# A change to a kernel

A Trainium2 kernel in raw Bass. Each change is traced through the code before it is run; then its result is given, and at the end why.

## The inputs

From the reference program:

~~~python
kernel_name = 'mk_decoder_preln_d1_seqx_r4_db1b48'
~~~

The reference program's inputs, by name, type and shape:

~~~text
x: float32 [4, 1024, 256]
ctx_1024: float32 [4, 77, 256]
L0_attn_Wq: float32 [256, 256]
L0_attn_Wk: float32 [256, 256]
L0_attn_Wv: float32 [256, 256]
L0_attn_Wo: float32 [256, 256]
L0_ffn_W_exp: float32 [256, 1024]
L0_ffn_b_exp: float32 [1024]
L0_ffn_up_weights: float32 [10, 512, 2, 2]
L0_ffn_up_bias: float32 [1024]
L0_ffn_down_weights: float32 [10, 512, 2, 2]
L0_ffn_W_con: float32 [1024, 256]
L0_ffn_b_con: float32 [256]
L0_ffn_down_bias: float32 [256]
~~~

## The kernel

This version passes the check below. Parts that the changes do not touch are left out, as marked.

~~~python
from contextlib import ExitStack
import concourse.bass as bass
from concourse import mybir
F32 = mybir.dt.float32
BF16 = mybir.dt.bfloat16
ALU = mybir.AluOpType
ACT = mybir.ActivationFunctionType
AX = mybir.AxisListType
P = 128
B, L, D = 4, 1024, 256
NH, HD = 16, 16
S = 77
HID = 1024
KD = D // P
TT = L // P
HALF = 512
HT = HID // P
NG = 4
GH = NH // NG
PARTS = 3
Q_PART = [0, 0, 0, 1, 1, 2]
K_PART = [0, 1, 2, 0, 1, 0]
STACK = len(Q_PART) * HD
LN_EPS, Z_EPS = 1e-5, 1e-5
W_BLK = 16
CB = L // W_BLK
T = S + W_BLK - 1
BIG = 1e30
N_STAGE = 10
DC = D + 1
def attention_steps():
    return [(g, qc, kt) for g in range(NG) for qc in range(L // HALF) for kt in range((qc + 1) * HALF // P)]
def norm_units(kind, b):
    return ([("stats", kind, b, i) for i in range(4)] + [("variance", kind, b), ("rstd", kind, b)]
            + [("normal", kind, b, i) for i in range(4)])
def make_plan():
    ns = len(attention_steps())
    pace = 38
    front = lambda b: norm_units("x", b) + [("turn_x", b, i) for i in range(4)] + [("qk", b, i) for i in range(8)]
    back = lambda b: norm_units("student", b) + [("turn_s", b, i) for i in range(4)] + [("dist", b, i) for i in range(2)]
    values = lambda b: [("value", b, i) for i in range(TT // 2)]
    plan = [("context", b) for b in range(B)] + [("w_exp", i) for i in range(4)]
    plan += front(0) + values(0) + [("scores", 0, 0)]
    for b in range(B):
        fill = (back(b - 1) if b else []) + (front(b + 1) if b + 1 < B else [])
        done = 0
        for n in range(ns):
            if n + 1 < ns:
                plan.append(("scores", b, n + 1))
            plan.append(("products", b, n))
            upto = min(len(fill), max(0, (n - 1) * pace // (ns - 4)))
            plan += fill[done:upto]
            done = max(done, upto)
        assert done == len(fill)
        if b + 1 < B:
            plan += values(b + 1) + [("scores", b + 1, 0)]
        plan += [("wo", b, i) for i in range(TT // 2)]
    plan += back(B - 1)
    plan += [("w1", i) for i in range(4)] + [("warp",)]
    def ready(b):
        return ([("along", b, i) for i in range(TT // 2)] + norm_units("ffn", b)
                + [("turn_f", b, i) for i in range(4)])
    plan += ready(0)
    for b in range(B):
        plan += [("hidden", b, 0, m) for m in range(HT)]
        more = ready(b + 1) if b + 1 < B else []
        for m in range(HT):
            plan.append(("hidden", b, 1, m))
            plan += more[m * len(more) // HT:(m + 1) * len(more) // HT]
        plan += [("out", b, i) for i in range(TT // 2)]
    return plan
ITEM_KINDS = ("context", "w_exp", "turn_x", "qk", "value", "wo", "turn_s", "dist", "w1", "along", "turn_f", "out")
def layer(nc, x, ctx_in, Wq, Wk, Wv, Wo, W_exp, b_exp, up_w, up_b, down_w, W_con, b_con, down_b, out):
    steps = attention_steps()
    NS = len(steps)
    diag = [n for n, (g, qc, kt) in enumerate(steps) if kt * P >= qc * HALF]
    last_of = [n for n, (g, qc, kt) in enumerate(steps) if (kt + 1) * P == (qc + 1) * HALF]
    NO = len(last_of)
    def span(n):
        g, qc, kt = steps[n]
        q0 = max(qc * HALF, kt * P)
        return q0, (qc + 1) * HALF - q0
    plan = make_plan()
    item_of = {u: k for k, u in enumerate(u for u in plan if u[0] in ITEM_KINDS)}
    norm_of = {u[1:3]: k for k, u in enumerate(u for u in plan if u[0] == "variance")}
    def made(*unit):
        return item_of[unit] + 1
    def bank(*unit):
        return item_of[unit] % 2
    qk_dram = nc.dram_tensor("qk_parts", (B, 2, PARTS, D, L), BF16, kind="Internal").ap()
    dist_dram = nc.dram_tensor("dist", (B, S, L), F32, kind="Internal").ap()
    path_dram = nc.dram_tensor("path", (B, S, L), F32, kind="Internal").ap()
    mix_dram = nc.dram_tensor("mix", (HID, DC), F32, kind="Internal").ap()
    with ExitStack() as ctx:
        def sb(name, shape, dt=F32):
            return ctx.enter_context(nc.sbuf_tensor(name, shape, dt))
        def sem(name):
            return ctx.enter_context(nc.semaphore(name))
        X = sb("X", [P, B, TT, D])
        CTX = sb("CTX", [S, B, D])
        CTXT = sb("CTXT", [P, B, KD, S])
        AA = sb("AA", [S, B])
        IDENT = sb("IDENT", [P, P])
        ONES = sb("ONES", [P, S])
        MASK = sb("MASK", [P, P])
        WQKV = sb("WQKV", [P, KD, 3 * D])
        WOP = sb("WOP", [P, 2, D])
        BIAS = sb("BIAS", [P, D])
        BIAS2 = sb("BIAS2", [P, D])
        UPB = sb("UPB", [P, HT])
        BEFF = sb("BEFF", [P, HT])
        BEXP = sb("BEXP", [P, 8])
        ZT = sb("ZT", [P, HALF // 32])
        MIXA = sb("MIXA", [P, 8, DC])
        MIXT = sb("MIXT", [P, 4, DC])
        W1R = sb("W1R", [P, 8, DC])
        W2E = sb("W2E", [P, HT, DC])
        COEF = sb("COEF", [P, 2 * N_STAGE, 4, 4])
        STATS = sb("STATS", [P, TT, 6])
        MV = sb("MV", [P, TT, 2])
        VE = sb("VE", [P, TT])
        SD = sb("SD", [P, TT])
        RS = sb("RS", [P, TT])
        CORNER = sb("CORNER", [P, 1])
        START = sb("START", [P, 1])
        MIN2 = sb("MIN2", [P, CB])
        MOVE = sb("MOVE", [P, CB + 1])
        ENTER = sb("ENTER", [P, CB])
        XN = sb("XN", [P, TT, D])
        XNT = sb("XNT", [P, KD, L])
        ARENA = sb("ARENA", [P, ARENA_WORDS])
        at = [0]
        def view(words, dt=F32):
            a = ARENA[:, at[0]:at[0] + words]
            at[0] += words
            assert at[0] <= ARENA_WORDS, at[0]
            return a if dt == F32 else a.bitcast(dt)
        QP = view(2 * 2 * PARTS * L // 2, BF16).rearrange("p (m s c t) -> p m s c t", m=2, s=2, c=PARTS)
        at[0] = 0
        SNT = view(KD * L).rearrange("p (k t) -> p k t", k=KD)
        SQT = view(KD * L).rearrange("p (k t) -> p k t", k=KD)
        DSQ = view(L)
        DN = view(L)
        QST = view(2 * GH * L // 2, BF16).rearrange("p (u j t) -> p u j t", u=2, j=GH)
        KST = view(2 * GH * L // 2, BF16).rearrange("p (u j t) -> p u j t", u=2, j=GH)
        V1 = view(TT * NH * 32).rearrange("p (t h e) -> p t h e", t=TT, h=NH)
        A = view(2 * GH * HALF).rearrange("p (u j q) -> p u j q", u=2, j=GH)
        ONT = view(2 * L).rearrange("p (g t) -> p g t", g=2)
        TR = view(HALF).rearrange("p (t e) -> p t e", e=32)
        TB = view(2 * HALF).rearrange("p (q t e) -> p q t e", q=2, e=32)
        R1 = view(HALF)
        WE = A
        at[0] = 0
        DSK = view(T * CB).rearrange("p (t c) -> p t c", t=T)
        at[0] = 0
        PATH = view((T + 1) * (CB + 1)).rearrange("p (t c) -> p t c", t=T + 1)
        RSK = view((T + 1) * (CB + 1)).rearrange("p (t c) -> p t c", t=T + 1)
        LEFT_BACK = view(T * (CB + 1)).rearrange("p (t c) -> p t c", t=T)
        LEFT = LEFT_BACK[:, ::-1, ::-1]
        CODE_BACK = view((T + 1) * (CB + 1)).rearrange("p (t c) -> p t c", t=T + 1)
        CODE = CODE_BACK[:, ::-1]
        M2 = DSK
        UPM = CODE[:, 0:T, 0:CB]
        at[0] = 0
        HGE = view(2 * HT * HALF).rearrange("p (u m t) -> p u m t", u=2, m=HT)
        OUTB = view(2 * 2 * D).rearrange("p (u t d) -> p u t d", u=2, t=2)
        XFT = [XNT, view(KD * L).rearrange("p (k t) -> p k t", k=KD)]
        XB = view(TT * D).rearrange("p (t d) -> p t d", t=TT)
        PT = view(B * L)[0:S].rearrange("p (b t) -> p b t", b=B)
        W1E = MIXA.rearrange("p r d -> p (r d)")[:, 0:KD * HID].rearrange("p (k h) -> p k h", k=KD)
        psS = ctx.enter_context(nc.psum_tensor("psS", [P, 2, 2, HALF], F32))
        psO = ctx.enter_context(nc.psum_tensor("psO", [P, 2, HALF], F32))
        psW = ctx.enter_context(nc.psum_tensor("psW", [P, 2, HALF], F32))
        s_const = sem("s_const")
# ... lines 175 to 180 left out
        s_ready = sem("s_ready")
# ... lines 182 to 198 left out
        s_dist_out = sem("s_dist_out")
        s_dsk0 = sem("s_dsk0")
        s_dsk_in = sem("s_dsk_in")
        s_pre = sem("s_pre")
        s_row = sem("s_row")
        s_move = sem("s_move")
        s_enter = sem("s_enter")
        s_mark = sem("s_mark")
        s_path_out = sem("s_path_out")
        s_pt_in = sem("s_pt_in")
# ... lines 209 to 213 left out
        LAYOUT = {"A": (P, 1), "C": (16, 8), "D": (2, 64), "B": (1, P)}
        UP = [("A", [0, 1, 2]), ("C", [3, 4, 5]), ("D", [6, 7, 8]), ("B", [9])]
        DOWN = [(name, list(reversed(stages))) for name, stages in reversed(UP)]
        LOWBIT = {"A": 0, "C": 3, "D": 6, "B": 7}
        def pieces(name, dram, n):
            hi, lo = LAYOUT[name]
            if lo == 1:
                return [(0, P, dram.rearrange("(p r) c -> p r c", r=n))]
            v = dram.rearrange("(h r l) c -> h l r c", h=hi, r=n)
            return [(h * lo, lo, v[h]) for h in range(hi)]
        block = ctx.enter_context(nc.Block())
        @block.sync
        def _(sp):
# ... lines 227 to 238 left out
            def parts_out(b, m):
                for i in range(2):
                    sp.wait_ge(s_split, b * 8 + 4 * m + 2 * i + 2)
                    dst = qk_dram[b, i].rearrange("c (m p) t -> m p c t", m=2)[m]
                    sp.dma_start(dst, QP[:, m, i]).then_inc(s_parts_out, 16)
                sp.wait_ge(s_parts_out, b * 64 + 32 * (m + 1))
            def stack_in(b, g):
                if b * NG + g >= 2:
                    sp.wait_ge(s_qk, (b * NG + g - 1) * 2 * NS // NG)
                for slot in range(len(Q_PART)):
                    rows = slice(slot * HD, (slot + 1) * HD)
                    for i, (dst, part) in enumerate(((QST, Q_PART), (KST, K_PART))):
                        src = qk_dram[b, i, part[slot]].rearrange("(g j d) t -> g d j t", g=NG, j=GH)[g]
                        sp.dma_start(dst[rows, g % 2], src).then_inc(s_stack[g % 2], 16)
            def dist_out(b):
                sp.wait_ge(s_dn, b * 2 + 2)
                sp.dma_start(dist_dram[b], DN[0:S]).then_inc(s_dist_out, 16)
# ... lines 256 to 259 left out
            for b in range(B):
                stack_in(b, 2)
                if b:
# ... lines 263 to 269 left out
            sp.wait_ge(s_dsk0, 1)
            sp.wait_ge(s_dist_out, 16 * B)
            dist_v = dist_dram.rearrange("b i (w c) -> w b i c", w=W_BLK)
            for w in range(W_BLK):
                sp.dma_start(DSK[w:w + 97:32, w:w + S], dist_v[w]).then_inc(s_dsk_in, 16)
            sp.wait_ge(s_mark, T + 1)
            path_v = path_dram.rearrange("b i (w c) -> w b i c", w=W_BLK)
            for w in range(W_BLK):
                sp.dma_start(path_v[w], PATH[w:w + 97:32, w:w + S, 0:CB]).then_inc(s_path_out, 16)
            sp.wait_ge(s_path_out, 16 * W_BLK)
            sp.dma_start(PT, path_dram.rearrange("b i t -> i b t")).then_inc(s_pt_in, 16)
# ... lines 281 to 287 left out
        def _(pool):
            n_const = [0]
            def const(ins):
                ins.then_inc(s_const, 1)
                n_const[0] += 1
# ... lines 293 to 296 left out
            const(pool.memset(CORNER[:], BIG))
# ... lines 298 to 312 left out
            def load(dst, src):
                pool.dma_start(dst, src).then_inc(s_mix_dma, 16)
                n_dma[0] += 16
            def loaded():
                pool.wait_ge(s_mix_dma, n_dma[0])
            def mixed():
                pool.wait_ge(s_mix, n_mix[0])
            def mix(ins):
                ins.then_inc(s_mix, 1)
                n_mix[0] += 1
            for u, (plan, w) in enumerate(((UP, up_w), (DOWN, down_w))):
                for name, stages in plan:
# ... lines 325 to 343 left out
                        def halves(t):
                            return t[:, :, 0:width].rearrange("p (a x c) d -> p x a c d", x=2, c=c_n)
# ... lines 346 to 373 left out
        @block.scalar
        def _(act):
            for u in plan:
                kind = u[0]
                if kind == "variance":
                    act.wait_ge(s_var, norm_of[u[1:]] + 1)
                    nc.scalar.activation(SD[:], VE[:], ACT.Sqrt).then_inc(s_sd, 1)
                elif kind == "qk":
                    _, b, i = u
                    m, s, h = i // 4, (i // 2) % 2, i % 2
                    if i == 0 and b >= 2:
                        act.wait_ge(s_dist_out, 16 * (b - 1))
                    act.wait_ge(s_ready, made(*u))
                    nc.scalar.activation(QP[:, m, s, 0, h * HALF:(h + 1) * HALF], psW[:, bank(*u)], ACT.Copy,
                                         scale=0.25 if s == 0 else 1.0).then_inc(s_part1, 1)
                elif kind == "scores":
                    _, b, n = u
                    q0, N = span(n)
                    G = b * NS + n
                    for a in range(2):
                        act.wait_ge(s_qk, 2 * G + a + 1)
                        if G >= 2 and a == 0:
                            act.wait_ge(s_av, G - 1)
                        nc.scalar.activation(A[:, G % 2, 2 * a:2 * a + 2, 0:N], psS[:, a, :, 0:N],
                                             ACT.Square).then_inc(s_sq, 1)
                elif kind == "turn_s":
                    _, b, i = u
                    h, k = i // 2, i % 2
                    act.wait_ge(s_free, made(*u))
                    nc.scalar.activation(SQT[:, k, h * HALF:(h + 1) * HALF], SNT[:, k, h * HALF:(h + 1) * HALF],
                                         ACT.Square).then_inc(s_sqt, 1)
                elif kind == "dist":
                    _, b, h = u
                    act.wait_ge(s_free, made(*u))
                    nc.scalar.activation(DN[0:S, h * HALF:(h + 1) * HALF], DSQ[0:S, h * HALF:(h + 1) * HALF],
                                         ACT.Sqrt).then_inc(s_dn, 1)
                elif kind == "hidden":
                    _, b, h, m = u
                    n = h * HT + m
                    if m == 0 and b:
                        act.wait_ge(s_ready, made("out", b - 1, 2 * h + 1))
                    act.wait_ge(s_hid, b * 2 * HT + n + 1)
                    nc.scalar.activation(HGE[:, h, m], psS[:, (n % 4) // 2, n % 2], ACT.Gelu,
                                         bias=BEFF[:, m:m + 1]).then_inc(s_gelu, 1)
        @block.vector
        def _(dve):
            n_vec = [0]
            def vec(ins):
                ins.then_inc(s_vec, 1)
                n_vec[0] += 1
            def settled():
                dve.wait_ge(s_vec, n_vec[0])
# ... lines 426 to 433 left out
            def mask(b, n):
                dve.wait_ge(s_sq, 2 * (b * NS + n) + 2)
                blk = A[:, (b * NS + n) % 2, :, 0:P]
                nc.vector.tensor_tensor(out=blk, in0=blk, in1=MASK[:].unsqueeze(1).to_broadcast([P, GH, P]),
                                        op=ALU.mult).then_inc(s_mask, 1)
            def heads_out(b, n):
                g, qc, kt = steps[n]
                o = b * NO + last_of.index(n)
                dve.wait_ge(s_av, b * NS + n + 1)
                nc.vector.transpose(TR.rearrange("p t e -> p (t e)"), psO[:, o % 2]).then_inc(s_o_read, 1)
                dve.wait_ge(s_o_read, o + 1)
                vec(nc.vector.tensor_scalar(ZT[:], TR[:, :, HD], Z_EPS, None, ALU.add))
                settled()
                vec(nc.vector.reciprocal(ZT[:], ZT[:]))
                settled()
                vec(nc.vector.tensor_tensor(out=TB[:, qc, :, HD * (g % 2):HD * (g % 2 + 1)], in0=TR[:, :, 0:HD],
                                            in1=ZT[:].unsqueeze(2).to_broadcast([P, HALF // 32, HD]), op=ALU.mult))
                settled()
                if g % 2:
                    nc.vector.transpose(ONT[:, g // 2, qc * HALF:(qc + 1) * HALF],
                                        TB[:, qc].rearrange("p t e -> p (t e)")).then_inc(s_ont, 1)
            def forward():
                for t in range(T):
                    dve.wait_ge(s_row, t + 1)
                    above, row = RSK[:, t], RSK[:, t + 1]
                    nc.vector.tensor_tensor(out=MIN2[:], in0=above[:, 1:CB + 1], in1=above[:, 0:CB], op=ALU.min).then_inc(s_pre, 1)
                    nc.vector.stream_shuffle(row[:, 0:1], above[:, CB:CB + 1], FROM_LEFT).then_inc(s_pre, 1)
                    dve.wait_ge(s_pre, 2 * t + 2)
                    nc.vector.tensor_tensor_scan(row[:, 1:CB + 1], MIN2[:], DSK[:, t], row[:, 0:1],
                                                 ALU.min, ALU.add).then_inc(s_row, 1)
                dve.wait_ge(s_row, T + 1)
            def moves():
                up, dg = RSK[:, 0:T, 1:CB + 1], RSK[:, 0:T, 0:CB]
                vec(nc.vector.tensor_tensor(out=M2, in0=up, in1=dg, op=ALU.min))
                vec(nc.vector.tensor_tensor(out=UPM, in0=up, in1=dg, op=ALU.is_lt))
                vec(nc.vector.memset(CODE[:, T], 1.0))
                vec(nc.vector.memset(CODE[:, 0:T, CB], 0.0))
                vec(nc.vector.memset(LEFT[:, :, CB], 0.0))
                settled()
                vec(nc.vector.tensor_scalar(UPM, UPM, -2.0, 1.0, ALU.mult, ALU.add))
                vec(nc.vector.tensor_tensor(out=LEFT[:, :, 0:CB], in0=M2, in1=RSK[:, 1:T + 1, 0:CB], op=ALU.is_gt))
                settled()
                vec(nc.vector.scalar_tensor_tensor(out=CODE[:, 0:T, 0:CB], in0=LEFT[:, :, 0:CB], scalar=0.0, in1=UPM,
                                                   op0=ALU.is_equal, op1=ALU.mult))
                vec(nc.vector.memset(PATH[:, T], 0.0))
                settled()
                nc.vector.tensor_copy(PATH[:, T, CB:CB + 1], START[:]).then_inc(s_mark, 1)
                vec(nc.vector.stream_shuffle(LEFT[:, 0:T - 1, CB], LEFT[:, 1:T, 0], FROM_RIGHT))
                vec(nc.vector.stream_shuffle(CODE[:, 0:T - 1, CB], CODE[:, 1:T, 0], FROM_RIGHT))
                settled()
            def backward():
                for s in range(T):
                    t = T - 1 - s
                    below, row = PATH[:, t + 1], PATH[:, t]
                    dve.wait_ge(s_mark, s + 1)
                    nc.vector.tensor_tensor(out=MOVE[:], in0=below, in1=CODE[:, t + 1], op=ALU.mult).then_inc(s_move, 1)
                    nc.vector.stream_shuffle(row[:, CB:CB + 1], below[:, 0:1], FROM_RIGHT).then_inc(s_enter, 1)
                    dve.wait_ge(s_move, s + 1)
                    nc.vector.scalar_tensor_tensor(out=ENTER[:], in0=MOVE[:, 0:CB], scalar=-1.0, in1=MOVE[:, 1:CB + 1],
                                                   op0=ALU.is_equal, op1=ALU.max).then_inc(s_enter, 1)
                    dve.wait_ge(s_enter, 2 * s + 2)
                    nc.vector.tensor_tensor_scan(row[:, 0:CB][:, ::-1], LEFT_BACK[:, s, 0:CB], ENTER[:, ::-1],
                                                 row[:, CB:CB + 1], ALU.mult, ALU.add).then_inc(s_mark, 1)
            for u in plan:
# ... lines 498 to 529 left out
                elif kind == "normal":
                    _, what, b, i = u
                    for t in (2 * i, 2 * i + 1):
                        ins = nc.vector.tensor_scalar(XN[:, t], X[:, b, t], MV[:, t, 0:1], RS[:, t:t + 1],
                                                      ALU.subtract, ALU.mult)
                    ins.then_inc(s_xn, 1)
                elif kind in ("turn_x", "turn_s", "turn_f"):
# ... lines 537 to 540 left out
                    dst = {"turn_x": XNT, "turn_s": SNT, "turn_f": XFT[b % 2]}[kind]
# ... lines 542 to 574 left out
                elif kind == "dist":
                    _, b, h = u
                    nc.vector.tensor_scalar(DSQ[0:S, h * HALF:(h + 1) * HALF], got[0:S], AA[:, b:b + 1], 0.0,
                                            ALU.add, ALU.max).then_inc(s_free, 1)
                    if u == ("dist", B - 1, 1):
                        dve.wait_ge(s_dist_out, 16 * B)
                        nc.vector.memset(DSK, 0.0).then_inc(s_dsk0, 1)
                        vec(nc.vector.memset(RSK[:, 0], BIG))
                        settled()
                        nc.vector.tensor_copy(RSK[:, 0, 0:1], CORNER[:]).then_inc(s_row, 1)
# ... lines 585 to 587 left out
                elif kind == "warp":
                    vec(nc.vector.tensor_tensor(out=BEFF[:], in0=UPB[:], in1=W1R[:, :, D], op=ALU.add))
                    dve.wait_ge(s_dsk_in, 16 * W_BLK)
                    forward()
                    moves()
                    backward()
# ... lines 594 to 606 left out
        def _(pe):
# ... lines 608 to 611 left out
            def scores(b, n):
                g, qc, kt = steps[n]
                q0, N = span(n)
                G = b * NS + n
# ... lines 616 to 624 left out
            def products(b, n):
                g, qc, kt = steps[n]
                q0, N = span(n)
                G = b * NS + n
# ... lines 629 to 641 left out
            for u in plan:
                kind = u[0]
                if kind in ITEM_KINDS:
                    if item_of[u] >= 2:
                        pe.wait_ge(s_free, item_of[u] - 1)
                    W = psW[:, bank(*u)]
# ... lines 648 to 657 left out
                elif kind in ("turn_x", "turn_s", "turn_f"):
# ... lines 659 to 662 left out
                    for t in range(4):
                        ins = nc.tensor.transpose(W[:, t * P:(t + 1) * P], XN[:, 4 * h + t, k * P:(k + 1) * P], IDENT[:])
# ... lines 665 to 693 left out
                elif kind == "dist":
# ... lines 695 to 697 left out
                    for k in range(KD):
# ... lines 699 to 709 left out
                elif kind == "along":
                    _, b, i = u
                    if b == 0 and i == 0:
                        pe.wait_ge(s_pt_in, 16)
                    for j in range(2):
                        t = 2 * i + j
                        ins = nc.tensor.matmul(W[:, j * D:(j + 1) * D], PT[:, b, t * P:(t + 1) * P], CTX[:, b],
# ... lines 717 to 739 left out
N_CONST = 5 + 2 + 2 * B
ARENA_WORDS = 27300
N_MIX = 1 + 2 * N_STAGE * 6
N_MIX_DMA = 16 * (2 * (3 * 1 + 3 * 16 + 3 * 2 + 1) + 1 + 2 * ((1 + 16) + (16 + 2) + (2 + 1)) + 1 + 2)
FROM_LEFT = [W_BLK] + list(range(W_BLK - 1)) + list(range(W_BLK, 32))
FROM_RIGHT = list(range(1, 32)) + [31]
_INS = ['x', 'ctx_1024', 'L0_attn_Wq', 'L0_attn_Wk', 'L0_attn_Wv', 'L0_attn_Wo', 'L0_ffn_W_exp', 'L0_ffn_b_exp',
        'L0_ffn_up_weights', 'L0_ffn_up_bias', 'L0_ffn_down_weights', 'L0_ffn_W_con', 'L0_ffn_b_con', 'L0_ffn_down_bias']
def kernel(**inputs):
# ... lines 749 to 753 left out
    for name in _INS:
        a = np.ascontiguousarray(inputs[name])
        arrays[f"in_{name}"] = a
        args.append(nc.dram_tensor(f"in_{name}", a.shape, mybir.dt.from_np(a.dtype), kind="ExternalInput").ap())
    args.append(nc.dram_tensor("out_0", (B, L, D), F32, kind="ExternalOutput").ap())
# ... lines 759 to 762 left out
~~~

## The check

Each version is built for the chip and then run in the instruction-level simulator with its race detector on. The run must end, and the outputs must be finite and agree with the reference within bounds. A version can fail by a data race, a semaphore race, a deadlock, NaN or inf, wrong values, a read of memory that it has not written, or a refusal by the build. The simulator fills memory that was never written with NaN and refuses most reads of bytes that still belong to an earlier tile.

## Change 1, to the kernel above

~~~diff
--- before.py
+++ after.py
@@ -28,47 +28,51 @@
 BIG = 1e30
 N_STAGE = 10
 DC = D + 1
+PASS = [slice(0, 96), slice(96, 128)]
+CH, GRP, RING = 23, 4, 8
+CP = CB + 2
 def attention_steps():
     return [(g, qc, kt) for g in range(NG) for qc in range(L // HALF) for kt in range((qc + 1) * HALF // P)]
 def norm_units(kind, b):
     return ([("stats", kind, b, i) for i in range(4)] + [("variance", kind, b), ("rstd", kind, b)]
             + [("normal", kind, b, i) for i in range(4)])
+def spread(parts, fill):
+    plan = []
+    for n, units in enumerate(parts):
+        plan += units + fill[n * len(fill) // len(parts):(n + 1) * len(fill) // len(parts)]
+    return plan
 def make_plan():
     ns = len(attention_steps())
-    pace = 38
     front = lambda b: norm_units("x", b) + [("turn_x", b, i) for i in range(4)] + [("qk", b, i) for i in range(8)]
     back = lambda b: norm_units("student", b) + [("turn_s", b, i) for i in range(4)] + [("dist", b, i) for i in range(2)]
     values = lambda b: [("value", b, i) for i in range(TT // 2)]
+    warp = lambda p: ([("warp_start", p)] + [("forward", p, t) for t in range(T)] + [("moves", p)]
+                      + [("backward", p, t) for t in reversed(range(T))])
+    ready = lambda b: ([("along", b, i) for i in range(TT // 2)] + norm_units("ffn", b)
+                       + [("turn_f", b, i) for i in range(4)])
     plan = [("context", b) for b in range(B)] + [("w_exp", i) for i in range(4)]
     plan += front(0) + values(0) + [("scores", 0, 0)]
     for b in range(B):
-        fill = (back(b - 1) if b else []) + (front(b + 1) if b + 1 < B else [])
-        done = 0
-        for n in range(ns):
-            if n + 1 < ns:
-                plan.append(("scores", b, n + 1))
-            plan.append(("products", b, n))
-            upto = min(len(fill), max(0, (n - 1) * pace // (ns - 4)))
-            plan += fill[done:upto]
-            done = max(done, upto)
-        assert done == len(fill)
+        steps = [([("scores", b, n + 1)] if n + 1 < ns else []) + [("products", b, n)] for n in range(ns)]
         if b + 1 < B:
-            plan += values(b + 1) + [("scores", b + 1, 0)]
-        plan += [("wo", b, i) for i in range(TT // 2)]
-    plan += back(B - 1)
-    plan += [("w1", i) for i in range(4)] + [("warp",)]
-    def ready(b):
-        return ([("along", b, i) for i in range(TT // 2)] + norm_units("ffn", b)
-                + [("turn_f", b, i) for i in range(4)])
+            plan += steps[0] + spread(steps[1:-3], (back(b - 1) if b else []) + front(b + 1))
+            plan += sum(steps[-3:], []) + values(b + 1) + [("scores", b + 1, 0)] + [("wo", b, i) for i in range(TT // 2)]
+        else:
+            plan += steps[0] + spread(steps[1:9], back(b - 1))
+            rest = steps[9:] + [[("wo", b, i)] for i in range(TT // 2)] + [[u] for u in back(b)]
+            rest.insert(4, [("w1", i) for i in range(4)] + [("bias",)])
+            plan += spread(rest, warp(0))
     plan += ready(0)
+    parts = []
     for b in range(B):
-        plan += [("hidden", b, 0, m) for m in range(HT)]
+        parts += [[("hidden", b, 0, m)] for m in range(HT)]
         more = ready(b + 1) if b + 1 < B else []
         for m in range(HT):
-            plan.append(("hidden", b, 1, m))
-            plan += more[m * len(more) // HT:(m + 1) * len(more) // HT]
-        plan += [("out", b, i) for i in range(TT // 2)]
-    return plan
+            parts.append([("hidden", b, 1, m)] + more[m * len(more) // HT:(m + 1) * len(more) // HT])
+            if (b, m) == (B - 2, 0):
+                warped = len(parts) - 1
+        parts += [[("out", b, i)] for i in range(TT // 2)]
+    return plan + spread(parts[:warped], warp(1)) + sum(parts[warped:], [])
 ITEM_KINDS = ("context", "w_exp", "turn_x", "qk", "value", "wo", "turn_s", "dist", "w1", "along", "turn_f", "out")
 def layer(nc, x, ctx_in, Wq, Wk, Wv, Wo, W_exp, b_exp, up_w, up_b, down_w, W_con, b_con, down_b, out):
     steps = attention_steps()
@@ -88,8 +92,12 @@
     def bank(*unit):
         return item_of[unit] % 2
     qk_dram = nc.dram_tensor("qk_parts", (B, 2, PARTS, D, L), BF16, kind="Internal").ap()
-    dist_dram = nc.dram_tensor("dist", (B, S, L), F32, kind="Internal").ap()
-    path_dram = nc.dram_tensor("path", (B, S, L), F32, kind="Internal").ap()
+    dist_dram = nc.dram_tensor("dist", (B, W_BLK * (T + 1) * CB), F32, kind="Internal").ap()
+    path_dram = nc.dram_tensor("path", (B, W_BLK * (T + 1) * CB), BF16, kind="Internal").ap()
+    def by_step(dram, b):
+        return dram[b, 0:W_BLK * T * CB].rearrange("(w t c) -> w t c", w=W_BLK, t=T)
+    def by_row(dram, b):
+        return dram[b].rearrange("(w t c) -> t w c", w=W_BLK, t=T + 1)[0:S]
     mix_dram = nc.dram_tensor("mix", (HID, DC), F32, kind="Internal").ap()
     with ExitStack() as ctx:
         def sb(name, shape, dt=F32):
@@ -123,11 +131,12 @@
         RS = sb("RS", [P, TT])
         CORNER = sb("CORNER", [P, 1])
         START = sb("START", [P, 1])
-        MIN2 = sb("MIN2", [P, CB])
-        MOVE = sb("MOVE", [P, CB + 1])
-        ENTER = sb("ENTER", [P, CB])
-        XN = sb("XN", [P, TT, D])
-        XNT = sb("XNT", [P, KD, L])
+        MOVE = sb("MOVE", [P, CB + 1], BF16)
+        ENTER = sb("ENTER", [P, CB], BF16)
+        FIRST = sb("FIRST", [P, CB + 1], BF16)
+        XX = sb("XX", [P, TT * D + KD * L])
+        XN = XX[:, 0:TT * D].rearrange("p (t d) -> p t d", t=TT)
+        XNT = XX[:, TT * D:TT * D + KD * L].rearrange("p (k t) -> p k t", k=KD)
         ARENA = sb("ARENA", [P, ARENA_WORDS])
         at = [0]
         def view(words, dt=F32):
@@ -135,12 +144,22 @@
             at[0] += words
             assert at[0] <= ARENA_WORDS, at[0]
             return a if dt == F32 else a.bitcast(dt)
+        def view_back():
+            return (view(KD * L).rearrange("p (k t) -> p k t", k=KD), view(KD * L).rearrange("p (k t) -> p k t", k=KD),
+                    view(L), view(L))
         QP = view(2 * 2 * PARTS * L // 2, BF16).rearrange("p (m s c t) -> p m s c t", m=2, s=2, c=PARTS)
         at[0] = 0
-        SNT = view(KD * L).rearrange("p (k t) -> p k t", k=KD)
-        SQT = view(KD * L).rearrange("p (k t) -> p k t", k=KD)
-        DSQ = view(L)
-        DN = view(L)
+        BACK = [view_back()] * (B - 1)
+        R1 = ARENA[:, at[0]:at[0] + HALF]
+        ROWS = view((RING + 1) * (CB + 1)).rearrange("p (t c) -> p t c", t=RING + 1)
+        MINS = view(RING * CB).rearrange("p (t c) -> p t c", t=RING)
+        UPM = view(GRP * CB // 2, BF16).rearrange("p (t c) -> p t c", t=GRP)
+        warp_end = at[0]
+        at[0] = 0
+        DSK = view(2 * CH * CB).rearrange("p (u t c) -> p u t c", u=2, t=CH)
+        CODE = view((T + 1) * CP // 2, BF16).rearrange("p (t c) -> p t c", t=T + 1)
+        LEFT0 = XX[:, 0:T * CP // 2].bitcast(BF16).rearrange("p (t c) -> p t c", t=T)
+        at[0] = warp_end
         QST = view(2 * GH * L // 2, BF16).rearrange("p (u j t) -> p u j t", u=2, j=GH)
         KST = view(2 * GH * L // 2, BF16).rearrange("p (u j t) -> p u j t", u=2, j=GH)
         V1 = view(TT * NH * 32).rearrange("p (t h e) -> p t h e", t=TT, h=NH)
@@ -148,25 +167,18 @@
         ONT = view(2 * L).rearrange("p (g t) -> p g t", g=2)
         TR = view(HALF).rearrange("p (t e) -> p t e", e=32)
         TB = view(2 * HALF).rearrange("p (q t e) -> p q t e", q=2, e=32)
-        R1 = view(HALF)
+        ZERO = TB.rearrange("p q t e -> p (q t e)")[:, 0:W_BLK * (T + 1) * CB // P]
         WE = A
-        at[0] = 0
-        DSK = view(T * CB).rearrange("p (t c) -> p t c", t=T)
-        at[0] = 0
-        PATH = view((T + 1) * (CB + 1)).rearrange("p (t c) -> p t c", t=T + 1)
-        RSK = view((T + 1) * (CB + 1)).rearrange("p (t c) -> p t c", t=T + 1)
-        LEFT_BACK = view(T * (CB + 1)).rearrange("p (t c) -> p t c", t=T)
-        LEFT = LEFT_BACK[:, ::-1, ::-1]
-        CODE_BACK = view((T + 1) * (CB + 1)).rearrange("p (t c) -> p t c", t=T + 1)
-        CODE = CODE_BACK[:, ::-1]
-        M2 = DSK
-        UPM = CODE[:, 0:T, 0:CB]
-        at[0] = 0
+        at[0] = warp_end
+        BACK = BACK + [view_back()]
+        XN_LAST = view(TT * D).rearrange("p (t d) -> p t d", t=TT)
+        at[0] = warp_end
+        LEFT = [LEFT0, view(T * CP // 2, BF16).rearrange("p (t c) -> p t c", t=T)]
         HGE = view(2 * HT * HALF).rearrange("p (u m t) -> p u m t", u=2, m=HT)
         OUTB = view(2 * 2 * D).rearrange("p (u t d) -> p u t d", u=2, t=2)
         XFT = [XNT, view(KD * L).rearrange("p (k t) -> p k t", k=KD)]
         XB = view(TT * D).rearrange("p (t d) -> p t d", t=TT)
-        PT = view(B * L)[0:S].rearrange("p (b t) -> p b t", b=B)
+        PT = view(3 * L)[0:S].rearrange("p (b t) -> p b t", b=3)
         W1E = MIXA.rearrange("p r d -> p (r d)")[:, 0:KD * HID].rearrange("p (k h) -> p k h", k=KD)
         psS = ctx.enter_context(nc.psum_tensor("psS", [P, 2, 2, HALF], F32))
         psO = ctx.enter_context(nc.psum_tensor("psO", [P, 2, HALF], F32))
@@ -197,7 +209,11 @@
         s_sqt = sem("s_sqt")
         s_dn = sem("s_dn")
         s_dist_out = sem("s_dist_out")
+        s_zero = sem("s_zero")
         s_dsk0 = sem("s_dsk0")
+        s_ring = sem("s_ring")
+        s_kind = sem("s_kind")
+        s_moves = sem("s_moves")
         s_dsk_in = sem("s_dsk_in")
         s_pre = sem("s_pre")
         s_row = sem("s_row")
@@ -252,14 +268,21 @@
                         sp.dma_start(dst[rows, g % 2], src).then_inc(s_stack[g % 2], 16)
             def dist_out(b):
                 sp.wait_ge(s_dn, b * 2 + 2)
-                sp.dma_start(dist_dram[b], DN[0:S]).then_inc(s_dist_out, 16)
+                if b == 0:
+                    sp.wait_ge(s_zero, 16 * B)
+                sp.dma_start(by_row(dist_dram, b), BACK[b][3][0:S].rearrange("p (w c) -> p w c", w=W_BLK)).then_inc(s_dist_out, 16)
+            sp.wait_ge(s_const, N_CONST)
+            for b in range(B):
+                sp.dma_start(dist_dram[b].rearrange("(p n) -> p n", p=P), ZERO).then_inc(s_zero, 16)
             parts_out(0, 0)
             stack_in(0, 0)
             stack_in(0, 1)
             parts_out(0, 1)
             for b in range(B):
+                if b == B - 1:
+                    dist_out(b - 1)
                 stack_in(b, 2)
-                if b:
+                if 0 < b < B - 1:
                     dist_out(b - 1)
                 stack_in(b, 3)
                 if b + 1 < B:
@@ -267,17 +290,6 @@
                         parts_out(b + 1, m)
                         stack_in(b + 1, m)
             dist_out(B - 1)
-            sp.wait_ge(s_dsk0, 1)
-            sp.wait_ge(s_dist_out, 16 * B)
-            dist_v = dist_dram.rearrange("b i (w c) -> w b i c", w=W_BLK)
-            for w in range(W_BLK):
-                sp.dma_start(DSK[w:w + 97:32, w:w + S], dist_v[w]).then_inc(s_dsk_in, 16)
-            sp.wait_ge(s_mark, T + 1)
-            path_v = path_dram.rearrange("b i (w c) -> w b i c", w=W_BLK)
-            for w in range(W_BLK):
-                sp.dma_start(path_v[w], PATH[w:w + 97:32, w:w + S, 0:CB]).then_inc(s_path_out, 16)
-            sp.wait_ge(s_path_out, 16 * W_BLK)
-            sp.dma_start(PT, path_dram.rearrange("b i t -> i b t")).then_inc(s_pt_in, 16)
             for b in range(B):
                 for i in range(TT // 2):
                     sp.wait_ge(s_free, made("out", b, i))
@@ -294,6 +306,7 @@
             const(pool.memset(MASK[:], 1.0))
             const(pool.memset(ONES[:], 1.0))
             const(pool.memset(START[:], 0.0))
+            const(pool.memset(ZERO, 0.0))
             const(pool.memset(CORNER[:], BIG))
             pool.wait_ge(s_const, n_const[0])
             const(pool.affine_select(out=IDENT[:], in_=IDENT[:], compare_op=ALU.not_equal, fill=1.0, base=0,
@@ -320,8 +333,8 @@
             def mix(ins):
                 ins.then_inc(s_mix, 1)
                 n_mix[0] += 1
-            for u, (plan, w) in enumerate(((UP, up_w), (DOWN, down_w))):
-                for name, stages in plan:
+            for u, (groups, w) in enumerate(((UP, up_w), (DOWN, down_w))):
+                for name, stages in groups:
                     for st in stages:
                         for p0, n, src in pieces(name, w[st].rearrange("q o i -> q (o i)"), 4):
                             load(COEF[p0:p0 + n, u * N_STAGE + st], src)
@@ -371,6 +384,33 @@
                 load(W2E[p0:p0 + n, :, 0:D], v)
             loaded()
             assert (n_mix[0], n_dma[0]) == (N_MIX, N_MIX_DMA), (n_mix, n_dma)
+            def distances(p, k):
+                for b in SEQS[p]:
+                    pool.dma_start(DSK[32 * b:32 * b + W_BLK, k % 2],
+                                   by_step(dist_dram, b)[:, k * CH:(k + 1) * CH]).then_inc(s_dsk_in, 16)
+            for u in plan:
+                if u[0] == "warp_start":
+                    p = u[1]
+                    pool.wait_ge(s_dist_out, 16 * (SEQS[p][-1] + 1))
+                    if p == 0:
+                        pool.memset(DSK, 0.0).then_inc(s_dsk0, 1)
+                        pool.wait_ge(s_dsk0, 1)
+                    for k in range(2):
+                        distances(p, k)
+                elif u[0] == "forward" and u[2] and u[2] % CH == 0 and u[2] // CH + 1 < T // CH:
+                    _, p, t = u
+                    pool.wait_ge(s_row, p * (T + 1) + t + 1)
+                    distances(p, t // CH + 1)
+                elif u[0] == "backward" and u[2] == 0:
+                    p = u[1]
+                    pool.wait_ge(s_mark, (p + 1) * (T + 1))
+                    for b in SEQS[p]:
+                        pool.dma_start(by_step(path_dram, b), CODE[32 * b:32 * b + W_BLK, 1:T + 1, 0:CB]).then_inc(s_path_out, 16)
+                    pool.wait_ge(s_path_out, 16 * (SEQS[p][-1] + 1))
+                    for b in SEQS[p]:
+                        if b >= 3:
+                            pool.wait_ge(s_ready, made("along", b - 3, TT // 2 - 1))
+                        pool.dma_start(PT[:, b % 3].rearrange("p (w c) -> p w c", w=W_BLK), by_row(path_dram, b)).then_inc(s_pt_in, 16)
         @block.scalar
         def _(act):
             for u in plan:
@@ -400,16 +440,20 @@
                     _, b, i = u
                     h, k = i // 2, i % 2
                     act.wait_ge(s_free, made(*u))
+                    SNT, SQT = BACK[b][0:2]
                     nc.scalar.activation(SQT[:, k, h * HALF:(h + 1) * HALF], SNT[:, k, h * HALF:(h + 1) * HALF],
                                          ACT.Square).then_inc(s_sqt, 1)
                 elif kind == "dist":
                     _, b, h = u
                     act.wait_ge(s_free, made(*u))
+                    DSQ, DN = BACK[b][2:4]
                     nc.scalar.activation(DN[0:S, h * HALF:(h + 1) * HALF], DSQ[0:S, h * HALF:(h + 1) * HALF],
                                          ACT.Sqrt).then_inc(s_dn, 1)
                 elif kind == "hidden":
                     _, b, h, m = u
                     n = h * HT + m
+                    if m == 0 and b == 0:
+                        act.wait_ge(s_dist_out, 16 * B)
                     if m == 0 and b:
                         act.wait_ge(s_ready, made("out", b - 1, 2 * h + 1))
                     act.wait_ge(s_hid, b * 2 * HT + n + 1)
@@ -439,6 +483,8 @@
             def heads_out(b, n):
                 g, qc, kt = steps[n]
                 o = b * NO + last_of.index(n)
+                if (b, n) == (0, last_of[0]):
+                    dve.wait_ge(s_zero, 16 * B)
                 dve.wait_ge(s_av, b * NS + n + 1)
                 nc.vector.transpose(TR.rearrange("p t e -> p (t e)"), psO[:, o % 2]).then_inc(s_o_read, 1)
                 dve.wait_ge(s_o_read, o + 1)
@@ -452,48 +498,68 @@
                 if g % 2:
                     nc.vector.transpose(ONT[:, g // 2, qc * HALF:(qc + 1) * HALF],
                                         TB[:, qc].rearrange("p t e -> p (t e)")).then_inc(s_ont, 1)
-            def forward():
-                for t in range(T):
-                    dve.wait_ge(s_row, t + 1)
-                    above, row = RSK[:, t], RSK[:, t + 1]
-                    nc.vector.tensor_tensor(out=MIN2[:], in0=above[:, 1:CB + 1], in1=above[:, 0:CB], op=ALU.min).then_inc(s_pre, 1)
-                    nc.vector.stream_shuffle(row[:, 0:1], above[:, CB:CB + 1], FROM_LEFT).then_inc(s_pre, 1)
-                    dve.wait_ge(s_pre, 2 * t + 2)
-                    nc.vector.tensor_tensor_scan(row[:, 1:CB + 1], MIN2[:], DSK[:, t], row[:, 0:1],
-                                                 ALU.min, ALU.add).then_inc(s_row, 1)
-                dve.wait_ge(s_row, T + 1)
-            def moves():
-                up, dg = RSK[:, 0:T, 1:CB + 1], RSK[:, 0:T, 0:CB]
-                vec(nc.vector.tensor_tensor(out=M2, in0=up, in1=dg, op=ALU.min))
-                vec(nc.vector.tensor_tensor(out=UPM, in0=up, in1=dg, op=ALU.is_lt))
-                vec(nc.vector.memset(CODE[:, T], 1.0))
-                vec(nc.vector.memset(CODE[:, 0:T, CB], 0.0))
-                vec(nc.vector.memset(LEFT[:, :, CB], 0.0))
+            def warp_start(p):
+                q = PASS[p]
+                vec(nc.vector.memset(ROWS[q, 0], BIG))
+                vec(nc.vector.memset(FIRST[q], 0.0))
                 settled()
-                vec(nc.vector.tensor_scalar(UPM, UPM, -2.0, 1.0, ALU.mult, ALU.add))
-                vec(nc.vector.tensor_tensor(out=LEFT[:, :, 0:CB], in0=M2, in1=RSK[:, 1:T + 1, 0:CB], op=ALU.is_gt))
+                vec(nc.vector.tensor_copy(FIRST[q, CB:CB + 1], START[q]))
+                nc.vector.tensor_copy(ROWS[q, 0, 0:1], CORNER[q]).then_inc(s_row, 1)
+            def find_moves(p, g, part):
+                q, r, rows = PASS[p], g * GRP % RING, slice(g * GRP, (g + 1) * GRP)
+                if part == 0:
+                    if g and r == 0:
+                        nc.vector.tensor_copy(ROWS[q, 0], ROWS[q, RING]).then_inc(s_ring, 1)
+                        dve.wait_ge(s_ring, p * N_WRAP + g * GRP // RING)
+                    nc.vector.tensor_tensor(out=UPM[q], in0=ROWS[q, r:r + GRP, 1:CB + 1], in1=ROWS[q, r:r + GRP, 0:CB],
+                                            op=ALU.is_lt).then_inc(s_kind, 1)
+                elif part == 1:
+                    nc.vector.tensor_tensor(out=LEFT[p][q, rows, 0:CB], in0=MINS[q, r:r + GRP],
+                                            in1=ROWS[q, r + 1:r + GRP + 1, 1:CB + 1], op=ALU.is_gt).then_inc(s_kind, 1)
+                elif part == 2:
+                    dve.wait_ge(s_kind, 2 * (p * (T // GRP) + g + 1))
+                    nc.vector.scalar_tensor_tensor(out=CODE[q, rows, 0:CB], in0=UPM[q], scalar=-2.0, in1=LEFT[p][q, rows, 0:CB],
+                                                   op0=ALU.mult, op1=ALU.subtract).then_inc(s_moves, 1)
+            def forward(p, t):
+                q, n = PASS[p], p * T + t
+                above = ROWS[q, (t - 1) % RING + 1 if t else 0]
+                row, least = ROWS[q, t % RING + 1], MINS[q, t % RING]
+                if t % CH == 0:
+                    dve.wait_ge(s_dsk_in, 16 * sum(len(SEQS[i]) * (t // CH + 1 if i == p else T // CH) for i in range(p + 1)))
+                dve.wait_ge(s_row, p * (T + 1) + t + 1)
+                nc.vector.tensor_tensor(out=least, in0=above[:, 1:CB + 1], in1=above[:, 0:CB], op=ALU.min).then_inc(s_pre, 1)
+                nc.vector.stream_shuffle(row[:, 0:1], above[:, CB:CB + 1], FROM_LEFT).then_inc(s_pre, 1)
+                dve.wait_ge(s_pre, 2 * n + 2)
+                nc.vector.tensor_tensor_scan(row[:, 1:CB + 1], least, DSK[q, t // CH % 2, t % CH], row[:, 0:1],
+                                             ALU.min, ALU.add).then_inc(s_row, 1)
+                if t >= GRP:
+                    find_moves(p, t // GRP - 1, t % GRP)
+            def moves(p):
+                q = PASS[p]
+                dve.wait_ge(s_row, (p + 1) * (T + 1))
+                for part in range(3):
+                    find_moves(p, T // GRP - 1, part)
+                dve.wait_ge(s_moves, (p + 1) * (T // GRP))
+                vec(nc.vector.memset(CODE[q, T], 0.0))
+                vec(nc.vector.memset(CODE[q, T - 1, CB:CB + 1], 0.0))
+                vec(nc.vector.memset(LEFT[p][q, T - 1, CB:CB + 1], 0.0))
+                vec(nc.vector.stream_shuffle(LEFT[p][q, 0:T - 1, CB], LEFT[p][q, 1:T, 0], FROM_RIGHT))
+                vec(nc.vector.stream_shuffle(CODE[q, 0:T - 1, CB], CODE[q, 1:T, 0], FROM_RIGHT))
                 settled()
-                vec(nc.vector.scalar_tensor_tensor(out=CODE[:, 0:T, 0:CB], in0=LEFT[:, :, 0:CB], scalar=0.0, in1=UPM,
-                                                   op0=ALU.is_equal, op1=ALU.mult))
-                vec(nc.vector.memset(PATH[:, T], 0.0))
-                settled()
-                nc.vector.tensor_copy(PATH[:, T, CB:CB + 1], START[:]).then_inc(s_mark, 1)
-                vec(nc.vector.stream_shuffle(LEFT[:, 0:T - 1, CB], LEFT[:, 1:T, 0], FROM_RIGHT))
-                vec(nc.vector.stream_shuffle(CODE[:, 0:T - 1, CB], CODE[:, 1:T, 0], FROM_RIGHT))
-                settled()
-            def backward():
-                for s in range(T):
-                    t = T - 1 - s
-                    below, row = PATH[:, t + 1], PATH[:, t]
-                    dve.wait_ge(s_mark, s + 1)
-                    nc.vector.tensor_tensor(out=MOVE[:], in0=below, in1=CODE[:, t + 1], op=ALU.mult).then_inc(s_move, 1)
-                    nc.vector.stream_shuffle(row[:, CB:CB + 1], below[:, 0:1], FROM_RIGHT).then_inc(s_enter, 1)
-                    dve.wait_ge(s_move, s + 1)
-                    nc.vector.scalar_tensor_tensor(out=ENTER[:], in0=MOVE[:, 0:CB], scalar=-1.0, in1=MOVE[:, 1:CB + 1],
-                                                   op0=ALU.is_equal, op1=ALU.max).then_inc(s_enter, 1)
-                    dve.wait_ge(s_enter, 2 * s + 2)
-                    nc.vector.tensor_tensor_scan(row[:, 0:CB][:, ::-1], LEFT_BACK[:, s, 0:CB], ENTER[:, ::-1],
-                                                 row[:, CB:CB + 1], ALU.mult, ALU.add).then_inc(s_mark, 1)
+                nc.vector.tensor_copy(ENTER[q, 0:1], START[q]).then_inc(s_mark, 1)
+            def backward(p, t):
+                q, n = PASS[p], p * T + T - 1 - t
+                below, row = CODE[q, t + 2] if t + 1 < T else FIRST[q], CODE[q, t + 1]
+                dve.wait_ge(s_mark, n + p + 1)
+                nc.vector.scalar_tensor_tensor(out=MOVE[q], in0=row[:, 0:CB + 1], scalar=1.0, in1=below[:, 0:CB + 1],
+                                               op0=ALU.add, op1=ALU.mult).then_inc(s_move, 1)
+                dve.wait_ge(s_move, n + 1)
+                nc.vector.scalar_tensor_tensor(out=ENTER[q], in0=MOVE[q, 0:CB], scalar=-1.0, in1=MOVE[q, 1:CB + 1],
+                                               op0=ALU.is_equal, op1=ALU.max).then_inc(s_enter, 1)
+                nc.vector.stream_shuffle(row[:, CB:CB + 1], below[:, 0:1], FROM_RIGHT).then_inc(s_enter, 1)
+                dve.wait_ge(s_enter, 2 * n + 2)
+                nc.vector.tensor_tensor_scan(row[:, 0:CB][:, ::-1], LEFT[p][q, t, 1:CB + 1][:, ::-1], ENTER[q, ::-1],
+                                             row[:, CB:CB + 1], ALU.mult, ALU.add).then_inc(s_mark, 1)
             for u in plan:
                 kind = u[0]
                 if kind in ITEM_KINDS and kind != "qk":
@@ -530,7 +596,8 @@
                 elif kind == "normal":
                     _, what, b, i = u
                     for t in (2 * i, 2 * i + 1):
-                        ins = nc.vector.tensor_scalar(XN[:, t], X[:, b, t], MV[:, t, 0:1], RS[:, t:t + 1],
+                        dst = XN_LAST if (what, b) == ("student", B - 1) else XN
+                        ins = nc.vector.tensor_scalar(dst[:, t], X[:, b, t], MV[:, t, 0:1], RS[:, t:t + 1],
                                                       ALU.subtract, ALU.mult)
                     ins.then_inc(s_xn, 1)
                 elif kind in ("turn_x", "turn_s", "turn_f"):
@@ -538,7 +605,7 @@
                     h, k = i // 2, i % 2
                     if kind == "turn_s" and i == 0 and b + 1 < B:
                         dve.wait_ge(s_parts_out, 64 * (b + 2))
-                    dst = {"turn_x": XNT, "turn_s": SNT, "turn_f": XFT[b % 2]}[kind]
+                    dst = {"turn_x": XNT, "turn_s": BACK[b][0], "turn_f": XFT[b % 2]}[kind]
                     nc.vector.tensor_copy(dst[:, k, h * HALF:(h + 1) * HALF], got).then_inc(s_free, 1)
                 elif kind == "qk":
                     _, b, i = u
@@ -574,23 +641,22 @@
                                             op=ALU.add).then_inc(s_free, 1)
                 elif kind == "dist":
                     _, b, h = u
+                    DSQ = BACK[b][2]
                     nc.vector.tensor_scalar(DSQ[0:S, h * HALF:(h + 1) * HALF], got[0:S], AA[:, b:b + 1], 0.0,
                                             ALU.add, ALU.max).then_inc(s_free, 1)
-                    if u == ("dist", B - 1, 1):
-                        dve.wait_ge(s_dist_out, 16 * B)
-                        nc.vector.memset(DSK, 0.0).then_inc(s_dsk0, 1)
-                        vec(nc.vector.memset(RSK[:, 0], BIG))
-                        settled()
-                        nc.vector.tensor_copy(RSK[:, 0, 0:1], CORNER[:]).then_inc(s_row, 1)
                 elif kind == "w1":
                     h, k = u[1] // 2, u[1] % 2
                     nc.vector.tensor_copy(W1E[:, k, h * HALF:(h + 1) * HALF], got).then_inc(s_free, 1)
-                elif kind == "warp":
+                elif kind == "bias":
                     vec(nc.vector.tensor_tensor(out=BEFF[:], in0=UPB[:], in1=W1R[:, :, D], op=ALU.add))
-                    dve.wait_ge(s_dsk_in, 16 * W_BLK)
-                    forward()
-                    moves()
-                    backward()
+                elif kind == "warp_start":
+                    warp_start(u[1])
+                elif kind == "forward":
+                    forward(*u[1:])
+                elif kind == "moves":
+                    moves(u[1])
+                elif kind == "backward":
+                    backward(*u[1:])
                 elif kind == "out":
                     _, b, i = u
                     if i == 0:
@@ -660,8 +726,9 @@
                     h, k = i // 2, i % 2
                     what = {"turn_x": "x", "turn_s": "student", "turn_f": "ffn"}[kind]
                     pe.wait_ge(s_xn, 4 * norm_of[what, b] + 2 * h + 2)
+                    src = XN_LAST if (what, b) == ("student", B - 1) else XN
                     for t in range(4):
-                        ins = nc.tensor.transpose(W[:, t * P:(t + 1) * P], XN[:, 4 * h + t, k * P:(k + 1) * P], IDENT[:])
+                        ins = nc.tensor.transpose(W[:, t * P:(t + 1) * P], src[:, 4 * h + t, k * P:(k + 1) * P], IDENT[:])
                 elif kind == "qk":
                     _, b, i = u
                     m, s, h = i // 4, (i // 2) % 2, i % 2
@@ -695,6 +762,7 @@
                     _, b, h = u
                     cols = slice(h * HALF, (h + 1) * HALF)
                     pe.wait_ge(s_free, made("turn_s", b, 2 * h + 1))
+                    SNT, SQT = BACK[b][0:2]
                     for k in range(KD):
                         nc.tensor.matmul(W[0:S], CTXT[:, b, k], SNT[:, k, cols], start=k == 0, stop=False)
                     pe.wait_ge(s_sqt, b * 4 + 2 * h + 2)
@@ -709,11 +777,11 @@
                         ins = nc.tensor.transpose(W[:, r * P:(r + 1) * P], W1R[:, 4 * h + r, k * P:(k + 1) * P], IDENT[:])
                 elif kind == "along":
                     _, b, i = u
-                    if b == 0 and i == 0:
-                        pe.wait_ge(s_pt_in, 16)
+                    if i == 0:
+                        pe.wait_ge(s_pt_in, 16 * SEQS_UNTIL[b])
                     for j in range(2):
                         t = 2 * i + j
-                        ins = nc.tensor.matmul(W[:, j * D:(j + 1) * D], PT[:, b, t * P:(t + 1) * P], CTX[:, b],
+                        ins = nc.tensor.matmul(W[:, j * D:(j + 1) * D], PT[:, b % 3, t * P:(t + 1) * P], CTX[:, b],
                                                start=True, stop=True)
                 elif kind == "hidden":
                     _, b, h, m = u
@@ -737,8 +805,11 @@
                                                    start=m == 0, stop=m == HT - 1)
                 if kind in ITEM_KINDS:
                     ins.then_inc(s_ready, 1)
-N_CONST = 5 + 2 + 2 * B
-ARENA_WORDS = 27300
+N_CONST = 6 + 2 + 2 * B
+ARENA_WORDS = 27430
+SEQS = [[0, 1, 2], [3]]
+SEQS_UNTIL = [3, 3, 3, 4]
+N_WRAP = (T // GRP - 1) * GRP // RING
 N_MIX = 1 + 2 * N_STAGE * 6
 N_MIX_DMA = 16 * (2 * (3 * 1 + 3 * 16 + 3 * 2 + 1) + 1 + 2 * ((1 + 16) + (16 + 2) + (2 + 1)) + 1 + 2)
 FROM_LEFT = [W_BLK] + list(range(W_BLK - 1)) + list(range(W_BLK, 32))
~~~

### Trace

1. Hunks, in order.
- Constants `PASS` (partitions 0:96 and 96:128), `CH, GRP, RING = 23, 4, 8`, `CP = 66`; the plan splits the single `warp` unit into `warp_start`, `forward`, `moves`, `backward` units, spread over attention (pass 0) and FFN (pass 1).
- `dist_dram`, `path_dram` become flat, viewed by `by_step` and `by_row`; the path is BF16.
- SBUF: `XX` holds `XN` and `XNT`; `BACK`, `ROWS`, `MINS`, `UPM`, `DSK`, `CODE`, `LEFT`, `ZERO`, `XN_LAST` views; `PT` has three slots; `R1` moves.
- Semaphores `s_zero`, `s_ring`, `s_kind`, `s_moves` are added.
- sync: zero fill, and `dist_out` skewed; old `DSK`/`PATH` DMAs and their waits (`s_dsk0`, `s_dist_out`, `s_mark`, `s_path_out`) removed.
- Pool: `ZERO` memset, `distances`, path DMAs. ACT: `BACK[b]`, and a wait for `s_dist_out` before `HGE`.
- DVE: `heads_out` waits `s_zero`; the warp is rewritten. PE: `src`, `BACK`, `SEQS_UNTIL`, `PT[:, b % 3]`. `N_CONST` 6+2+2B, `ARENA_WORDS` 27430.

2. Plan. T = 77+15 = 92; 92/23 = 4 chunks and 92/4 = 23 groups. `spread` over `rest` puts `warp(0)` from step 9 of b = 3 onwards, after `back(2)`; its last unit, `backward` 0, comes after `dist(3, 1)`. `warp(1)` ends before part `(B-2, 0)` of `hidden`, which starts emitting `ready(3)`. The order holds.

3. DRAM skew. `by_row` places (i, w) at (93w+i)*64; `by_step` reads (92w+t)*64, so t = i+w. The largest is 15*93+76 = 1471, below 16*92 = 1472. Each `dist_dram[b]` has 16*93*64 = 95232 elements, 744 per partition, which is the width of `ZERO`, so cells outside the band are written. `dist_out(0)` waits `s_zero` 64. For the path, `by_step` writes 1472 rows of 64 and `by_row` reads only up to row 1471, so no unwritten byte is read.

4. Arena, in words. Back views 6144; `ROWS` 585 to 6729; `MINS` 512 to 7241; `UPM` 128 to 7369. `DSK` 2944 plus `CODE` 3069 = 6013, inside 6144. `QST`, `KST`, `V1`, `A` 4*4096 to 23753; `ONT` 25801; `TR` 26313; `TB` 27337. That is 109348 bytes, under 27430*4 = 109720. The last `BACK` ends at 13513 and `XN_LAST` at 15561, exactly the `QST`/`KST` range. `LEFT[1]` 10405, `HGE` 18597, `OUTB` 19621, `XFT[1]` 21669, `XB` 23717, `PT` 26789. It fits.

5. Does pass 0 trample live bytes? Pool waits `s_dist_out` 48 before `pool.memset(DSK, 0.0)`; sequence 2's DMA follows ACT's `s_dn`, DVE's `DSQ` and PE's reads of `SNT` and `SQT`. `QP` was drained by `wait_ge(s_parts_out, ...)` on sync earlier. DVE touches `CODE` only after `s_dsk_in`. `LEFT0` lies over `XN`, which `turn_s` of sequence 2 left before step 9, and over the start of `XNT`, which `value` of sequence 3 was the last in attention to read, before its first step; sequence 3 uses `XN_LAST`. `R1` serves the `qk` work by its old role, and the last front is in b = 2. Closed on the printed lines.

6. Does pass 1 trample? `DN` of `BACK[3]` lies under `HGE`, and ACT waits `s_dist_out` 16*B first. `PT` lies over the end of `A`, `ONT`, `TR` and part of `TB`; pool waits `s_mark` 93, which DVE raises after evacuating every `wo`. Sequence 3 reuses slot 0 and waits `made("along", 0, 3)`. Pool issues it, and the Trainium skill's DMA page ties a dtype cast to GpSimd, so BF16 to F32 is legal there.

7. Forward ring. t = 0: above is slot 0, row slot 1, `s_row` 1. t = 8: above slot 8, row slot 1. t = 91: above slot 3, row slot 4. `s_pre` wait is 2n+2 with n = 92p+t, two increments a trip. Pass 1 starts at `s_row` 94 = 93+0+1.

8. Groups. g = 0 runs at t = 4, 5, 6; g = 1 at 8, 9, 10, reading slots 4..8 and `MINS[4:8]`, which t = 12 first overwrites. g = 2 runs at t = 12: slot 8 (row 7) is copied to slot 0, and t = 15 next rewrites slot 8. `N_WRAP` = 22*4//8 = 11, and even g from 2 to 22 gives 11 copies. g = 22 runs in `moves`. `s_kind` reaches 46 a pass, the wait's 2*(23p+g+1). Every row a group reads was waited for through `s_row`. Storage and ordering hold.

9. What does part 1 compute? Before, left-move was `in0=M2, in1=RSK[:, 1:T + 1, 0:CB], op=ALU.is_gt`. Column 0 of a row is the value shuffled from the left block, and cell c sits in column c+1, so `0:CB` is each cell's left neighbour. Now it is `in1=ROWS[q, r + 1:r + GRP + 1, 1:CB + 1]`: the cell's own finished cost. Does a shift elsewhere compensate? Old `LEFT_BACK[:, s, 0:CB]` is `LEFT[t, 1:CB+1]` reversed, and the new scan reads `LEFT[p][q, t, 1:CB + 1][:, ::-1]`. The output is still `rows, 0:CB`. So nothing compensates.

10. Is the own cost an equivalent test? The scan gives cell = min(least, left) + d with d a square root, at least 0. The new test holds only when left + d < least; the right one when left < least. With least 10, left 9, d 5: right answer left, new test 10 > 14 is false, so the code says diagonal or up. Distances come from normalised 256-wide rows, so d is large against the gaps between neighbouring accumulated costs. A path 77 rows by 1024 columns must take many left moves; the new one drops nearly all of them in inner rows, climbing quickly to row 0, where least is `BIG` and left still wins. The path matrix differs widely, stays finite, and enters `along` as a matmul operand.

11. Does the rest of the backtrace work? Code = -2*UPM - LEFT; MOVE = (code+1)*below gives 1 diagonal, -1 up, 0 left, -2 left with up; the -2 equals neither 1 nor -1 and `max` with 0 or 1 removes it. `CODE[T]` = 0 passes `FIRST`, whose column CB is `START`. In-place rows: `row[:, CB]` is rewritten only after `s_move`. `s_mark` n+p+1 counts right. So `LEFT` is the only bad quantity here.

12. `s_dsk_in`: chunks 0 and 1 are issued with no wait between them, while DVE waits 48 for chunk 0's three DMAs. The DMA page of the Trainium skill warns that two DMAs in flight sharing one semaphore let a later one's increments fill an earlier count. All come from the Pool queue; whether the detector treats that queue's increments as ordered is not shown. This is a possible semaphore race.

13. Remaining: the BF16 scan with a `[P, 1]` BF16 start has operand dtypes the vector page admits; partition ranges start at 0 or 96, with both inputs alike. `SNT`, `SQT`, `DSQ`, `DN` select the same `BACK[b]` on PE, ACT, DVE and sync. `N_CONST` counts the one new memset.

14. Ranking. The left-move compare is wrong on every schedule and yields finite, wrong alignments. The shared `s_dsk_in` is a possible race that may be reported sooner, but rests on how one queue is modelled. The forecast is wrong values.

Verdict before the run: it gives wrong values (chance of passing: 4 in 100).

### Result

The version failed with a semaphore race.

~~~text
SemaphoreRace: DVE (I-3161) waits for semaphore $132 s_dsk_in >= 48, which can be met by Pool (I-833) (incremented it to 16), Pool (I-834) (incremented it to 32), Pool (I-835) (incremented it to 48) and also by Pool (I-836) (incremented it to 64), Pool (I-837) (incremented it to 80), Pool (I-838) (incremented it to 96): on hardware the wait may pass after either.
~~~

## Trying a fix

Step 12 names this fault: the 48 that DVE awaits on `s_dsk_in` is chunk 0, I-833 to I-835, while I-836 to I-838 are chunk 1 in flight. One semaphore per `DSK` half separates them. Step 9's left-move operand, hidden behind the race, is mended too.

~~~diff
--- before.py
+++ after.py
@@ -215,5 +215,5 @@
         s_kind = sem("s_kind")
         s_moves = sem("s_moves")
-        s_dsk_in = sem("s_dsk_in")
+        s_dsk_in = [sem(f"s_dsk_in{i}") for i in range(2)]
         s_pre = sem("s_pre")
         s_row = sem("s_row")
@@ -388,5 +388,5 @@
                 for b in SEQS[p]:
                     pool.dma_start(DSK[32 * b:32 * b + W_BLK, k % 2],
-                                   by_step(dist_dram, b)[:, k * CH:(k + 1) * CH]).then_inc(s_dsk_in, 16)
+                                   by_step(dist_dram, b)[:, k * CH:(k + 1) * CH]).then_inc(s_dsk_in[k % 2], 16)
             for u in plan:
                 if u[0] == "warp_start":
@@ -516,5 +516,5 @@
                 elif part == 1:
                     nc.vector.tensor_tensor(out=LEFT[p][q, rows, 0:CB], in0=MINS[q, r:r + GRP],
-                                            in1=ROWS[q, r + 1:r + GRP + 1, 1:CB + 1], op=ALU.is_gt).then_inc(s_kind, 1)
+                                            in1=ROWS[q, r + 1:r + GRP + 1, 0:CB], op=ALU.is_gt).then_inc(s_kind, 1)
                 elif part == 2:
                     dve.wait_ge(s_kind, 2 * (p * (T // GRP) + g + 1))
@@ -526,5 +526,6 @@
                 row, least = ROWS[q, t % RING + 1], MINS[q, t % RING]
                 if t % CH == 0:
-                    dve.wait_ge(s_dsk_in, 16 * sum(len(SEQS[i]) * (t // CH + 1 if i == p else T // CH) for i in range(p + 1)))
+                    dve.wait_ge(s_dsk_in[t // CH % 2],
+                                16 * sum(len(SEQS[i]) * (t // CH // 2 + 1 if i == p else T // CH // 2) for i in range(p + 1)))
                 dve.wait_ge(s_row, p * (T + 1) + t + 1)
                 nc.vector.tensor_tensor(out=least, in0=above[:, 1:CB + 1], in1=above[:, 0:CB], op=ALU.min).then_inc(s_pre, 1)
~~~

Each semaphore now carries one chunk at a time: chunks 2 and 3 are issued behind `s_row`, after DVE has waited for chunks 0 and 1, and pass 1 starts behind `s_mark`. The waits are 48 and 96 in pass 0, then 112 and 128 on each semaphore. The operand `0:CB` restores the left neighbour. One more semaphore is used. The remaining risk is a second race in the reused arena or ring, or a fault resting on left-out lines. Chance of passing: 80 in 100.

The patched version passed the check.

The pass confirms that with one semaphore per `DSK` half no wait can be met by the other chunk's increments. It does not show what `0:CB` does alone, since both went in together, and the patched version was not run on a chip. The patch cures the fault: chunks 0 and 1 stay in flight together, no part of the change is given up, and the price is one more semaphore.

## Why change 1 failed

The rule that decides the case is on the Trainium skill's DMA page: when two DMAs in flight share one semaphore and a wait asks for only part of their increments, increments of the later one can fill the count awaited for the earlier one; the page's cure is one semaphore per in-flight slot. A chip is exposed too: DVE could scan `DSK` rows not yet landed. The page records stale reads of this kind on trn2; this kernel on a chip is not run.

Before the change the single wait, `dve.wait_ge(s_dsk_in, 16 * W_BLK)`, needed every DMA issued on the semaphore, so no increment could stand in for another.

The trace in hindsight. Step 12 found the cause but left it "possible", asking how the checker treats the Pool queue. For the chip the DMA page settles it: DMAs on one queue are not ordered in completion, so the race stood in the printed code on every schedule. Step 14 then ranked it below a fault visible only in the outputs at the end, although this wait comes first.

Step 9 and the inequality in step 10 hold by the code: `1:CB + 1` tests the cell's own cost, and the patched version has `0:CB`. How far the path would move, which step 10 estimates, no run shows: the effect alone is not run.

In step 8, t = 12 as the first overwrite fits `MINS[4:8]` and slots 5 to 8, but slot 4 is written again at t = 11 (11 % 8 + 1 = 4). Group 1 reads slot 4 only at t = 8, so the step's closing stands.

To carry over. When a DMA wait asks for only part of a semaphore's increments, as when one full-count wait is split into per-chunk waits, check whether later DMAs may already be in flight on the same semaphore, issued with no wait between them and the counted ones; if so, an intermediate count does not identify which chunk landed.
